# A change to a kernel

A Trainium2 kernel in raw Bass. Each change is traced through the code before it is run; then its result is given, and at the end why.

## The inputs

From the reference program:

~~~python
kernel_name = 'mk_metaformer_d4_conv_nchw256_r4_b13ede'
~~~

The reference program's inputs, by name, type and shape:

~~~text
x: float32 [4, 64, 16, 16]
L0_conv_fc_w: float32 [64, 64]
L0_conv_fc_b: float32 [64]
L0_conv_dist_w: float32 [16, 64]
L0_conv_bn_gamma: float32 [64]
L0_conv_bn_beta: float32 [64]
L0_ffn_router_w: float32 [8, 64]
L0_ffn_w1: float32 [8, 682, 64]
L0_ffn_w2: float32 [8, 64, 682]
L0_ffn_w3: float32 [8, 682, 64]
L1_conv_Wq: float32 [64, 64]
L1_conv_Wk: float32 [16, 64]
L1_conv_Wv: float32 [16, 64]
L1_conv_gamma_q: float32 [64]
L1_conv_beta_q: float32 [64]
L1_conv_gamma_v: float32 [16]
L1_conv_beta_v: float32 [16]
L1_conv_pos_w: float32 [16, 1, 7, 7]
L1_conv_pos_b: float32 [16]
L1_ffn_Wr: float32 [64, 8]
L1_ffn_br: float32 [8]
L1_ffn_W1: float32 [8, 64, 128]
L1_ffn_b1: float32 [8, 128]
L1_ffn_W2: float32 [8, 128, 64]
L1_ffn_b2: float32 [8, 64]
L1_ffn_gamma: float32 [64]
L1_ffn_beta: float32 [64]
L2_conv_w_qkv: float32 [384, 64, 3, 3]
L2_conv_head_scale: float32 [8]
L2_conv_w_out: float32 [64, 128, 1, 1]
L2_conv_gamma: float32 [64]
L2_conv_beta: float32 [64]
L2_ffn_gate_w: float32 [64, 8]
L2_ffn_gate_b: float32 [8]
L2_ffn_w1: float32 [8, 64, 256]
L2_ffn_b1: float32 [8, 256]
L2_ffn_w2: float32 [8, 256, 64]
L2_ffn_b2: float32 [8, 64]
L3_conv_w_l: float32 [32, 64, 3, 3]
L3_conv_s_l: float32 [32]
L3_conv_o_l: float32 [32]
L3_conv_w_r: float32 [32, 64, 3, 3]
L3_conv_s_r: float32 [32]
L3_conv_o_r: float32 [32]
L3_conv_w_t: float32 [32, 64, 3, 3]
L3_conv_s_t: float32 [32]
L3_conv_o_t: float32 [32]
L3_conv_w_b: float32 [32, 64, 3, 3]
L3_conv_s_b: float32 [32]
L3_conv_o_b: float32 [32]
L3_conv_w2: float32 [64, 32, 3, 3]
L3_conv_s2: float32 [64]
L3_conv_o2: float32 [64]
L3_conv_w1: float32 [64, 64, 1, 1]
L3_conv_s1: float32 [64]
L3_conv_o1: float32 [64]
L3_ffn_W_gat: float32 [64, 16]
L3_ffn_att_src: float32 [4, 4]
L3_ffn_att_dst: float32 [4, 4]
L3_ffn_b_gat: float32 [16]
L3_ffn_ln_gamma: float32 [16]
L3_ffn_ln_beta: float32 [16]
L3_ffn_W1: float32 [4, 64, 128]
L3_ffn_b1: float32 [4, 128]
L3_ffn_W2: float32 [4, 128, 64]
L3_ffn_b2: float32 [4, 64]
L3_ffn_edge_index: int32 [2, 262144]
~~~

## The kernel

This version passes the check below. Parts that the changes do not touch are left out, as marked.

~~~python
from contextlib import ExitStack
import numpy as np
import concourse.bass as bass
from concourse import mybir
F32 = mybir.dt.float32
F32R = mybir.dt.float32r
F16 = mybir.dt.float16
I32 = mybir.dt.int32
ALU = mybir.AluOpType
ACT = mybir.ActivationFunctionType
AX = mybir.AxisListType
P = 128
C = 64
B, HH, WW = 4, 16, 16
N = HH * WW
T = B * N
NB = T // P
HALF = 512
# ... lines 19 to 21 left out
        self.sem, self.n, self.base = sem, 0, 0
# ... lines 23 to 31 left out
class Shared:
    def __init__(self, nc, ctx):
        self.nc, self.ctx, self.sems, self.norms, self.backs, self.pads = nc, ctx, {}, 0, 0, 0
        self.dve_step = Chain(self.sem("dve_step"))
        self.act_step = Chain(self.sem("act_step"))
        sb = lambda name, shape: ctx.enter_context(nc.sbuf_tensor(name, shape, F32))
# ... lines 38 to 41 left out
        self.stat = sb("stat", [P, 4, NB])
        self.XT = sb("XT", [C + 1, T])
        self.Y = sb("Y", [C, T])
        self.Y2 = sb("Y2", [P, HALF])
        self.ident = sb("ident", [P, P])
        self.PS = ctx.enter_context(nc.psum_tensor("PS", [P, 8, HALF], F32))
    def sem(self, name):
        if name not in self.sems:
            self.sems[name] = self.nc.alloc_semaphore(name)
        return self.sems[name]
    def retire(self):
        kept = ("dve_step", "act_step", "norm_", "y_", "padded_zero", "early_", "l3k_")
# ... lines 54 to 56 left out
def over(ap, shape):
    return ap.unsqueeze(2).broadcast_to(shape)
def norm_vector(v, m, eps):
    k = m.norms + 1
    do = lambda ins: m.dve_step(v, ins)
    var, dev, rdev = (m.stat[:, j, :] for j in range(1, 4))
# ... lines 63 to 69 left out
    v.tensor_scalar(var.unsqueeze(2), m.moments[:, :, 7:8], eps, None, ALU.add).then_inc(m.sem("norm_var"), 1)
    do(v.tensor_tensor(m.Xn[:], m.X[:], m.moments[:, :, 6:7].broadcast_to(full), ALU.subtract))
    v.wait_ge(m.sem("norm_dev"), k)
# ... lines 73 to 75 left out
def norm_scalar(a, m):
    k = m.norms + 1
    a.wait_ge(m.sem("norm_var"), k)
    a.activation(m.stat[:, 2, :], m.stat[:, 1, :], ACT.Sqrt).then_inc(m.sem("norm_dev"), 1)
    for h in range(2):
        a.wait_ge(m.sem("norm_turned"), 2 * (k - 1) + h + 1)
        a.copy(m.XT[0:C, h * HALF:(h + 1) * HALF], m.PS[0:C, h, :]).then_inc(m.sem("norm_xt"), 1)
def image_copy(eng, m, padded, b, low):
    src = m.PS[0:C, b // 2, (b % 2) * N:(b % 2 + 1) * N].rearrange("c (h w) -> c h w", h=HH)
    dst = padded[low * C:(low + 1) * C, b, 1 - low:1 - low + HH, 1:1 + WW]
    return eng.copy(dst, src) if b < 2 else eng.tensor_copy(dst, src)
def images_scalar(a, m, padded):
    k = m.norms + 1
    a.wait_ge(m.sem("norm_var"), k)
    a.activation(m.stat[:, 2, :], m.stat[:, 1, :], ACT.Sqrt).then_inc(m.sem("norm_dev"), 1)
    a.wait_ge(m.sem("padded_zero"), m.pads + 1)
    a.wait_ge(m.sem("norm_turned"), 2 * (k - 1) + 1)
    for b in range(2):
        for low in range(2):
            image_copy(a, m, padded, b, low).then_inc(m.sem("norm_first"), 1)
    a.copy(m.XT[0:C, 0:HALF], m.PS[0:C, 0, :]).then_inc(m.sem("norm_xt"), 1)
def images_vector(v, m, padded):
    k = m.norms + 1
    v.wait_ge(m.sem("padded_zero"), m.pads + 1)
    v.wait_ge(m.sem("norm_turned"), 2 * (k - 1) + 2)
    for b in range(2, B):
        for low in range(2):
            image_copy(v, m, padded, b, low).then_inc(m.sem("norm_second"), 1)
    v.tensor_copy(m.XT[0:C, HALF:T], m.PS[0:C, 1, :]).then_inc(m.sem("norm_xt"), 1)
def images_tensor(t, m):
    k = m.norms + 1
    t.wait_ge(m.sem("norm_out"), k)
    for j in range(NB):
        last = t.transpose(m.PS[0:C, j // 4, (j % 4) * P:(j % 4 + 1) * P], m.Xn[:, j, :], m.ident[:])
        if j % 4 == 3:
            last.then_inc(m.sem("norm_turned"), 1)
def image_wait(t, m, h):
    t.wait_ge(m.sem("norm_second" if h else "norm_first"), B * (m.pads + 1))
def turn_tensor(t, m):
    t.wait_ge(m.sem("norm_out"), m.norms + 1)
    for j in range(NB):
        last = t.transpose(m.PS[0:C, j // 4, (j % 4) * P:(j % 4 + 1) * P], m.Xn[:, j, :], m.ident[:])
        if j % 4 == 3:
            last.then_inc(m.sem("norm_turned"), 1)
def norm_tensor(t, m):
    turn_tensor(t, m)
    t.wait_ge(m.sem("norm_xt"), 2 * (m.norms + 1))
def high_scalar(a, m, xs):
    k = m.norms + 1
    a.wait_ge(m.sem("norm_var"), k)
    a.activation(m.stat[:, 2, :], m.stat[:, 1, :], ACT.Sqrt).then_inc(m.sem("norm_dev"), 1)
    for h in range(2):
        a.wait_ge(m.sem("norm_turned"), 2 * (k - 1) + h + 1)
        a.copy(xs[0:C, h * HALF:(h + 1) * HALF], m.PS[0:C, h, :]).then_inc(m.sem("norm_xt"), 1)
def low_vector(v, m, xs, h, sem):
    part = slice(h * HALF, (h + 1) * HALF)
    v.wait_ge(m.sem("norm_xt"), 2 * m.norms + h + 1)
    v.tensor_tensor(xs[C:2 * C, part], m.PS[0:C, h, :], xs[0:C, part], ALU.subtract).then_inc(sem, 1)
def back_tensor(t, m, stacked=False):
    t.wait_ge(m.sem("y_ready"), m.backs + 1)
    if stacked:
        for j in range(NB // 2):
            last = t.transpose(m.PS[:, 7, j * P:(j + 1) * P], m.Y2[:, j * P:(j + 1) * P], m.ident[:])
    else:
        for j in range(NB):
            last = t.transpose(m.PS[:, 7, j * C:(j + 1) * C], m.Y[:, j * P:(j + 1) * P], m.ident[0:C, 0:C])
# ... lines 142 to 151 left out
def batch_stats_vector(v, m, rows, src, stats, agg, eps, gamma, beta, scale, shift, tag):
    do = lambda ins: m.dve_step(v, ins)
    for j, s in enumerate(src):
        do(v.bn_stats(stats[0:rows, j, :], s))
    do(v.bn_aggr(agg[0:rows, 0:2], stats[0:rows, 0:len(src), :]))
# ... lines 157 to 161 left out
    v.tensor_tensor(shift, beta, agg[0:rows, 5:6], ALU.subtract).then_inc(m.sem(tag + "_affine"), 1)
    v.wait_ge(m.sem(tag + "_affine"), 1)
def batch_stats_scalar(a, m, rows, agg, tag):
    a.wait_ge(m.sem(tag + "_var"), 1)
    a.activation(agg[0:rows, 3:4], agg[0:rows, 2:3], ACT.Sqrt).then_inc(m.sem(tag + "_dev"), 1)
def softmax_vector(v, m, p, rows, blocks, mx, tag, k):
# ... lines 168 to 170 left out
    v.tensor_tensor(p, p, over(mx, shape), ALU.subtract).then_inc(m.sem(tag + "_less_max"), 1)
# ... lines 172 to 189 left out
def load_stage(nc, m, w):
    with ExitStack() as ctx:
# ... lines 192 to 195 left out
        def _(sp):
            sp.dma_start(m.ident[:], w["ident"]).then_inc(loaded, 16)
            sp.dma_start(xc[:].rearrange("c (b n) -> c b n", b=B), w["x"]).then_inc(loaded, 16)
            sp.dma_start(m.XT[C:C + 1, :], w["ones"]).then_inc(loaded, 16)
            sp.wait_ge(loaded, 48)
        @block.tensor
        def _(t):
            t.wait_ge(loaded, 48)
            for j in range(NB):
                last = t.transpose(m.PS[:, 0, j * C:(j + 1) * C], xc[:, j * P:(j + 1) * P], m.ident[0:C, 0:C])
# ... lines 206 to 210 left out
EMB, NEAR = 16, 24
FAR2 = float(np.nextafter(np.float32(100.0), np.float32(200.0)))
DIST_ROWS = 64 + EMB
def l0_conv_stage(nc, m, w, ew):
    k = m.norms + 1
    with ExitStack() as ctx:
        sb = lambda name, shape: ctx.enter_context(nc.sbuf_tensor("l0c_" + name, shape, F32))
        dist_w, fc_w, bn = sb("dist_w", [C, EMB]), sb("fc_w", [C + 1, C]), sb("bn", [C, 2])
# ... lines 219 to 228 left out
        S = lambda name: m.sem("l0c_" + name)
# ... lines 230 to 232 left out
        def _(sp):
            sp.dma_start(dist_w[:], w["l0_dist_w"]).then_inc(S("w"), 16)
            sp.dma_start(fc_w[:], w["l0_fc_w"]).then_inc(S("w"), 16)
            sp.dma_start(bn[:], w["l0_bn"]).then_inc(S("w"), 16)
# ... lines 237 to 239 left out
        def _(g):
            ew.ready(g)
            for k, buf in enumerate((left, right)):
# ... lines 243 to 251 left out
        def _(a):
            norm_scalar(a, m)
            for h in range(2):
                half = slice(h * HALF, (h + 1) * HALF)
# ... lines 256 to 258 left out
                a.copy(right[0:EMB, half], m.PS[0:EMB, h, :]).then_inc(S("rows"), 1)
                a.mul(left[0:EMB, half], m.PS[0:EMB, h, :], 2.0).then_inc(S("rows"), 1)
                a.activation(left[32:32 + EMB, half], m.PS[0:EMB, h, :], ACT.Square).then_inc(S("rows"), 1)
                a.activation(right[64:64 + EMB, half], m.PS[0:EMB, h, :], ACT.Square).then_inc(S("rows"), 1)
            a.wait_ge(S("lin"), 1)
            a.copy(lin[:, :, 0:C], m.PS[:, 6, :].rearrange("p (n c) -> p n c", n=NB)).then_inc(S("lin_sb"), 1)
            for b in range(B):
                a.wait_ge(S("inc_turned"), b + 1)
                a.copy(incT[:, 2 * b:2 * b + 2, :], m.PS[:, 2 + b, :].rearrange("p (a n) -> p a n", a=2)).then_inc(S("incT"), 1)
            batch_stats_scalar(a, m, C, agg, "l0c_bn")
            a.activation(agg[:, 7:8], m.ident[0:C, 0:1], ACT.Silu).then_inc(S("table"), 1)
            a.wait_ge(S("rdev"), 1)
            a.activation(aff[:, 0:1], bn[:, 0:1], ACT.Copy, scale=agg[:, 4:5]).then_inc(S("scale"), 1)
# ... lines 272 to 274 left out
            a.activation(aff[:, 1:2], agg[:, 5:6], ACT.Identity, bias=bn[:, 1:2], scale=-1.0).then_inc(S("scale"), 1)
# ... lines 276 to 280 left out
        def _(t):
            norm_tensor(t, m)
            t.wait_ge(S("w"), 48)
            for h in range(2):
                t.matmul(m.PS[0:EMB, h, :], dist_w[:], m.XT[0:C, h * HALF:(h + 1) * HALF], start=True, stop=True).then_inc(S("emb"), 1)
# ... lines 286 to 298 left out
            t.transpose(m.PS[:, 7, 0:P], m.ident[:], m.ident[:]).then_inc(S("eye"), 1)
# ... lines 300 to 337 left out
        def _(v):
# ... lines 339 to 343 left out
            def nearest(b):
# ... lines 345 to 347 left out
                for r in range(NEAR // 8):
                    src = near if r == 0 else work
# ... lines 350 to 404 left out
HP = -(-HID // -(-HID // P))
HT = [(j * HP, min(HP, HID - j * HP)) for j in range(-(-HID // HP))]
RAWS = 2
RING0, HIDS, LAG = 3, 6, 4
class L0Weights:
    def __init__(self, nc, ctx, m):
        sb = lambda name, shape, dt=F32: ctx.enter_context(nc.sbuf_tensor("l0w_" + name, shape, dt))
        self.m = m
        self.hi, self.lo = sb("hi", [2 * C, E0, 2, HID], F32R), sb("lo", [2 * C, E0, 2, HID], F32R)
# ... lines 414 to 417 left out
        sb = lambda name, shape: ctx.enter_context(nc.sbuf_tensor("l0w_" + name, shape, F32))
        self.raw = [sb(f"raw{s}", [2 * C, 2, HID]) for s in range(RAWS)]
        self.w2 = sb("w2", [P, E0, len(HT), C])
    def sem(self, name):
        return self.m.sem("early_" + name)
    def load(self, sp, w):
        S, full, tail = self.sem, HT[:-1], HT[-1]
        sp.wait_ge(S("w2_zero"), 1)
        for e in range(E0):
            if e >= RAWS:
                sp.wait_ge(S("split"), e - RAWS + 1)
            for k, name in enumerate(("l0_w1", "l0_w3")):
                for r in range(2):
                    sp.dma_start(self.raw[e % RAWS][r * C:(r + 1) * C, k, :], w[name][e]).then_inc(S(f"raw{e % RAWS}"), 16)
# ... lines 432 to 440 left out
    def split(self, g):
        S = self.sem
        for e in range(E0):
            raw, hi, lo = self.raw[e % RAWS], self.hi[:, e], self.lo[:, e]
            g.wait_ge(S(f"raw{e % RAWS}"), 64 * (e // RAWS + 1))
            g.tensor_tensor(hi, raw[:], self.zeros[:].unsqueeze(2).broadcast_to([2 * C, 2, HID]), ALU.add).then_inc(S("hi"), 1)
            g.wait_ge(S("hi"), 2 * e + 1)
            g.tensor_tensor(lo, raw[:], hi, ALU.subtract).then_inc(S("split"), 1)
            w2, high, low = self.w2[0:HP, e], self.w2p[0:HP, e, :, 0:C], self.w2p[0:HP, e, :, C:2 * C]
            g.wait_ge(S(f"w2_{e}"), 32)
            g.tensor_tensor(high, w2, self.zeros[0:HP, 0:1].unsqueeze(2).broadcast_to([HP, len(HT), C]), ALU.add).then_inc(S("hi"), 1)
            g.wait_ge(S("hi"), 2 * e + 2)
            g.tensor_tensor(low, w2, high, ALU.subtract).then_inc(S("split2"), 1)
def l0_ffn_stage(nc, m, w, ew):
    with ExitStack() as ctx:
        sb = lambda name, shape, dt=F32: ctx.enter_context(nc.sbuf_tensor("l0f_" + name, shape, dt))
# ... lines 457 to 465 left out
        S = lambda name: m.sem("l0f_" + name)
# ... lines 467 to 483 left out
        def _(g):
            def add(e, h):
                g.wait_ge(S("part"), 2 * e + h + 1)
                if e == 0:
                    g.tensor_tensor(acc[:, h, :], part[:, h, :], ew.zeros[:, 0:1].broadcast_to([P, HALF]), ALU.add).then_inc(S("acc"), 1)
# ... lines 489 to 491 left out
            for q, (e, h, j) in enumerate(steps):
                k = HT[j][1]
                if not by_dve[q]:
# ... lines 495 to 497 left out
                    g.tensor_tensor(hid_lo[0:k, q % HIDS, :], hid[0:k, q % HIDS, :], hid_hi[0:k, q % HIDS, :], ALU.subtract).then_inc(S("low_pool"), 1)
# ... lines 499 to 561 left out
        def _(a):
            norm_scalar(a, m)
            a.wait_ge(m.sem("norm_xt"), 2 * m.norms + 2)
# ... lines 565 to 568 left out
            def high(q):
# ... lines 570 to 595 left out
        def _(v):
# ... lines 597 to 627 left out
            v.tensor_tensor(fold[:], m.ident[:, 0:C], m.ident[:, C:2 * C], ALU.add).then_inc(S("fold"), 1)
            norm_vector(v, m, 1e-5)
            v.wait_ge(S("xs"), 1)
            v.tensor_tensor(xs[C:2 * C, :], m.XT[0:C, :], xs[0:C, :], ALU.subtract).then_inc(S("xs"), 1)
# ... lines 632 to 635 left out
            for r, (kind, at) in enumerate(slots[1:], 1):
# ... lines 637 to 642 left out
                elif kind == "gate":
# ... lines 644 to 651 left out
                    if at == E0 - 1:
                        for h, done in enumerate((S("acc"), m.sem("y_ready"))):
                            v.wait_ge(S("acc"), 2 * (E0 - 1) + h)
                            v.tensor_tensor(acc[:, h, :], acc[:, h, :], part[:, h, :], ALU.add).then_inc(done, 1)
                else:
# ... lines 657 to 662 left out
                    if at and by_dve[at - 1]:
# ... lines 664 to 666 left out
                        v.tensor_tensor(hid_lo[0:kb, b % HIDS, :], hid[0:kb, b % HIDS, :], hid_hi[0:kb, b % HIDS, :], ALU.subtract).then_inc(S("low_dve"), 1)
# ... lines 668 to 674 left out
def l1_conv_stage(nc, m, w):
    with ExitStack() as ctx:
        sb = lambda name, shape, dt=F32: ctx.enter_context(nc.sbuf_tensor("l1c_" + name, shape, dt))
        raw7, raw = sb("raw7", [2 * C, VD]), sb("raw", [2 * C, 7, P])
        hi7, lo7, hi, lo = sb("hi7", [2 * C, VD], F32R), sb("lo7", [2 * C, VD], F32R), sb("hi", [2 * C, 7, P], F32R), sb("lo", [2 * C, 7, P], F32R)
# ... lines 680 to 693 left out
        S = lambda name: m.sem("l1c_" + name)
        rows_of = lambda j: VD if j == 0 else P
        bank = lambda j: 2 + 2 * (j % 3)
# ... lines 697 to 699 left out
        def _(sp):
            for k in range(2):
                half = slice(k * C, (k + 1) * C)
                sp.dma_start(raw7[half], w["l1_wv7"]).then_inc(S("raw7"), 16)
                sp.dma_start(raw[half, 0:2, :], w["l1_wv"]).then_inc(S("raw"), 16)
                sp.dma_start(raw[half, 2:6, :], w["l1_wq"]).then_inc(S("raw"), 16)
                sp.dma_start(raw[half, 6, :], w["l1_wk"]).then_inc(S("raw"), 16)
            for dst, src in ((bn6[:, 0:2, :], "l1_bnv"), (bn6[:, 2:6, :], "l1_bnq"), (bn7[:, 0, :], "l1_bnv7")):
                sp.dma_start(dst, w[src]).then_inc(S("bn"), 16)
            for dst, src in ((pos_w, "l1_pos_w"), (pos_b, "l1_pos_b"), (pick, "l1_pick")):
                sp.dma_start(dst[:], w[src]).then_inc(S("w"), 16)
            sp.wait_ge(S("vimg"), B)
            for r in range(R1):
                sp.dma_start(vrow[r * VD:(r + 1) * VD], vimg[:, :, r:r + HH, :]).then_inc(S("vrow"), 16)
        @block.gpsimd
        def _(g):
# ... lines 716 to 720 left out
            for k, (whole, high, low) in enumerate(((raw7[:], hi7[:], lo7[:]), (raw[:, 0:2, :], hi[:, 0:2, :], lo[:, 0:2, :]))):
                if k == 1:
                    g.wait_ge(S("raw"), 96)
                nothing = zeros[:, 0:1] if k == 0 else zeros[:, 0:1].unsqueeze(2)
                g.tensor_tensor(high, whole, nothing.broadcast_to(whole.shape), ALU.add).then_inc(S("hi"), 1)
                g.wait_ge(S("hi"), k + 1)
                g.tensor_tensor(low, whole, high, ALU.subtract).then_inc(S("split"), 1)
            g.wait_ge(S("high"), 1)
            g.tensor_tensor(lo[:, 2:7, :], raw[:, 2:7, :], hi[:, 2:7, :], ALU.subtract).then_inc(S("split"), 1)
        @block.tensor
        def _(t):
# ... lines 732 to 759 left out
            for j in range(7):
                t.wait_ge(S("split"), 1 if j == 0 else 2 if j < 3 else 3)
                if j == 3:
                    project(0, P, (hi[:, 6, :], lo[:, 6, :])).then_inc(S("key"), 1)
# ... lines 764 to 766 left out
                project(bank(j), rows_of(j), (hi7[:], lo7[:]) if j == 0 else (hi[:, j - 1, :], lo[:, j - 1, :])).then_inc(S("proj"), 1)
# ... lines 768 to 777 left out
        def _(a):
            high_scalar(a, m, xs)
            a.wait_ge(S("raw"), 96)
            a.copy(hi[:, 2:7, :], raw[:, 2:7, :]).then_inc(S("high"), 1)
            def take(j):
                a.wait_ge(S("proj"), j + 1)
                a.copy(proj[:, j - 1, :].rearrange("p (k f) -> p k f", k=2), m.PS[:, bank(j):bank(j) + 2, :]).then_inc(S("taken"), 1)
            def deviations(part, tag):
                a.wait_ge(S(tag + "_var"), 1)
                a.activation(part[:, :, 3:4], part[:, :, 2:3], ACT.Sqrt).then_inc(S(tag + "_dev"), 1)
# ... lines 788 to 823 left out
        def _(v):
# ... lines 825 to 828 left out
            v.wait_ge(S("bn"), 48)
            def statistics(j, agg):
# ... lines 831 to 835 left out
                for h in range(2):
                    src = proj[:, j - 1, h * HALF:(h + 1) * HALF] if j else m.PS[0:rows, bank(0) + h, :]
# ... lines 838 to 840 left out
            def affine(agg, aff, bn, tag):
# ... lines 842 to 847 left out
                v.tensor_tensor(aff[:, :, 1:2], bn[:, :, 1:2], agg[:, :, 5:6], ALU.subtract).then_inc(S(tag + "_affine"), 1)
# ... lines 849 to 884 left out
def l1_ffn_stage(nc, m, w, codes):
    with ExitStack() as ctx:
        sb = lambda name, shape, dt=F32: ctx.enter_context(nc.sbuf_tensor("l1f_" + name, shape, dt))
        wr, br = sb("wr", [C, E1]), sb("br", [B, E1])
        raw, b1 = sb("raw", [2 * C, E1, F1]), sb("b1", [F1, E1])
        hi, lo = sb("hi", [2 * C, E1, F1], F32R), sb("lo", [2 * C, E1, F1], F32R)
# ... lines 891 to 905 left out
        S = lambda name: m.sem("l1f_" + name)
        codes.packing(nc, ctx)
        nw = 8
        bank = lambda j: (2, 3, 1, 7)[j % 4]
# ... lines 910 to 912 left out
        def _(sp):
            for k in range(2):
                sp.dma_start(raw[k * C:(k + 1) * C, :, :], w["l1_w1"]).then_inc(S("raw"), 16)
            for dst, src in ((wr, "l1_wr"), (br, "l1_br"), (b1, "l1_b1"), (w2, "l1_w2"), (b2, "l1_b2"),
                             (lnw, "l1_ln"), (pickb, "pick4"), (ones, "ones4")):
                sp.dma_start(dst[:], w[src]).then_inc(S("w"), 16)
            codes.load(sp, w)
        @block.gpsimd
        def _(g):
# ... lines 922 to 924 left out
            g.wait_ge(S("raw"), 32)
            for k in range(2):
                part = slice(k * E1 // 2, (k + 1) * E1 // 2)
                shape = [2 * C, E1 // 2, F1]
                g.tensor_tensor(hi[:, part, :], raw[:, part, :], zeros[:, 0:1].unsqueeze(2).broadcast_to(shape), ALU.add).then_inc(S("hi"), 1)
                g.wait_ge(S("hi"), k + 1)
                g.tensor_tensor(lo[:, part, :], raw[:, part, :], hi[:, part, :], ALU.subtract).then_inc(S("split"), 1)
        @block.tensor
        def _(t):
            def up(j):
# ... lines 935 to 938 left out
                for part in (hi, lo):
                    last = t.matmul(m.PS[:, bank(j), :], part[:, e, :], xs[:, h * HALF:(h + 1) * HALF], start=(part is hi), stop=(part is lo))
# ... lines 941 to 953 left out
            t.transpose(m.PS[0:E1, 4, 0:B], rt[:, 0, 0:E1], m.ident[0:B, 0:B])
# ... lines 955 to 964 left out
            for j, (h, e) in enumerate(steps):
# ... lines 966 to 972 left out
        def _(a):
            def gelu(j):
                h, e = steps[j]
                a.wait_ge(S("up"), j + 1)
                a.activation(hid[:, j, :], m.PS[:, bank(j), :], ACT.Gelu, bias=b1[:, e:e + 1]).then_inc(S("hid"), 1)
            norm_scalar(a, m)
            a.wait_ge(m.sem("norm_xt"), 2 * m.norms + 2)
            a.copy(xs[0:C, :], m.XT[0:C, :]).then_inc(S("xs"), 1)
# ... lines 981 to 985 left out
            a.copy(gateT[:], m.PS[0:E1, 4, 0:B]).then_inc(S("gateT"), 1)
            a.wait_ge(S("b2g"), 1)
            m.act_step(a, a.copy(b2g[:], m.PS[:, 6, 0:B // 2]))
# ... lines 989 to 995 left out
            a.activation(m.stat[:, 2, :], m.stat[:, 1, :], ACT.Sqrt).then_inc(S("dev"), 1)
        @block.vector
        def _(v):
# ... lines 999 to 1001 left out
            v.wait_ge(m.sem("norm_xt"), 2 * m.norms + 2)
            do(v.tensor_reduce(mean[:], m.XT[0:C, :].rearrange("c (b n) -> c b n", b=B), AX.X, ALU.add))
            v.tensor_scalar(mean[:], mean[:], 1.0 / N, None, ALU.mult).then_inc(S("mean"), 1)
            v.wait_ge(S("xs"), 1)
            v.tensor_tensor(xs[C:2 * C, :], m.XT[0:C, :], xs[0:C, :], ALU.subtract).then_inc(S("xs"), 1)
# ... lines 1007 to 1021 left out
            v.tensor_tensor(rt[:, 0, 0:E1], rt[:, 0, 0:E1], mx[:].broadcast_to([B, E1]), ALU.subtract).then_inc(S("less_top"), 1)
# ... lines 1023 to 1034 left out
            mean8, var8, dev8, rdev8 = (m.stat[:, j, :] for j in range(4))
            full = [P, NB, C]
            turned, view = turned_result(m, True)
            do(v.tensor_tensor(view(R), view(m.Xn), turned, ALU.add))
            do(v.tensor_reduce(mean8, R[:], AX.X, ALU.add))
            do(v.tensor_scalar(mean8, mean8, 1.0 / C, None, ALU.mult))
            do(v.tensor_tensor(R[:], R[:], over(mean8, full), ALU.subtract))
# ... lines 1042 to 1047 left out
            do(v.tensor_tensor(R[:], R[:], lnw[:, 0:1, :].broadcast_to(full), ALU.mult))
            do(v.tensor_tensor(R[:], R[:], lnw[:, 1:2, :].broadcast_to(full), ALU.add))
            do(v.tensor_tensor(m.X[:], m.X[:], R[:], ALU.add))
    m.norms += 1
    m.backs += 1
HEADS2, D2 = 8, 16
INNER2 = HEADS2 * D2
PADH, PADW = HH + 2, WW + 2
TAPS = [(dy, dx) for dy in range(3) for dx in range(3)]
PAIRS = [(dy, dx) for dy in (0, 2) for dx in range(3)]
QUAD = 32
# ... lines 1059 to 1065 stand in the diff
        far = sb("far", [P, HEADS2, 2 * N])
# ... lines 1067 to 1074 stand in the diff
        root, root_hi, root_b = sb("root", [P, 2, T]), sb("root_hi", [P, 2, T], F32R), sb("root_b", [P, 2, T])
# ... lines 1076 to 1081 stand in the diff
        S = lambda name: m.sem("l2c_" + name)
        nw = 6 + 16
        quads = [(p, b) for p in range(2) for b in range(B)]
        n = 2 * len(quads)
        head_of = lambda r, p: 2 * r + p
# ... lines 1087 to 1097 stand in the diff
            for p in range(2):
                for r in range(4):
                    g = head_of(r, p)
                    rows = slice(QUAD * r, QUAD * (r + 1))
                    sp.dma_start(same[:, p, rows], w["head"][:, g, 0:QUAD]).then_inc(S("w"), 16)
# ... lines 1103 to 1123 stand in the diff
                t.wait_ge(S("squares"), x + 1)
                if c >= 2:
                    t.wait_ge(S("root"), c - 1)
                if c == 1:
                    t.wait_ge(S("rz"), 1)
                for h in range(2):
# ... lines 1130 to 1139 stand in the diff
                r, p = g // 2, g % 2
                for j in range(2):
                    last = t.matmul(m.PS[QUAD * r:QUAD * (r + 1), 5, p * N:(p + 1) * N], ones[:], pb[:, g, j * N:(j + 1) * N],
                                    start=(j == 0), stop=(j == 1), tile_position=(0, QUAD * r))
# ... lines 1144 to 1156 stand in the diff
            def sums(u):
                p, b = quads[u // 2]
                t.wait_ge(S("norms"), 3 + p)
                if u:
                    t.wait_ge(S("log"), u)
                else:
                    t.wait_ge(S("root"), 4)
                for z in range(2):
                    for r in (2 * (u % 2), 2 * (u % 2) + 1):
                        rows = slice(QUAD * r, QUAD * r + 4)
                        at = b * N + z * P
                        last = t.matmul(m.PS[:, 4 + r % 2, z * N:(z + 1) * N], norms[0][rows, p, at:at + P], norms[1][rows, p, b * N:(b + 1) * N],
                                        start=True, stop=True, tile_position=(QUAD * r, 0))
                last.then_inc(S("den"), 1)
            def scores(k):
# ... lines 1172 to 1177 left out
                for z in range(2):
                    for r in range(4):
                        rows = slice(QUAD * r, QUAD * (r + 1))
# ... lines 1181 to 1198 left out
            for j in range(NB):
                last = t.transpose(m.PS[:, 6 + j // 4, (j % 4) * P:(j % 4 + 1) * P], vc[:, j * P:(j + 1) * P], m.ident[:])
# ... lines 1201 to 1207 left out
                if k:
                    values(k - 1)
                if 2 * k + 4 < n:
                    sums(2 * k + 4)
            values(len(quads) - 1)
            t.wait_ge(S("log"), n)
            for h in range(2):
                t.wait_ge(S("o"), len(quads) - 2 + 2 * h)
                for p in range(2):
                    last = t.matmul(m.PS[0:C, 4 + h, :], wo[:, p, :], o[:, p, h * HALF:(h + 1) * HALF], start=(p == 0), stop=(p == 1))
                last.then_inc(S("out"), 1)
# ... lines 1219 to 1225 stand in the diff
            for g in range(HEADS2):
                a.activation(pb[:, g], far[:, g], ACT.Exp).then_inc(S("pb"), 1)
            flat = lambda x: x.rearrange("p (k f) -> p k f", k=2)
            a.wait_ge(S("conv"), 2)
            a.activation(flat(k2[:]), m.PS[:, 2:4, :], ACT.Square).then_inc(S("squares"), 1)
            for p in range(2):
                a.activation(flat(kz[:, p, :]), m.PS[:, 2:4, :], ACT.Copy, scale=parity[:, p:p + 1]).then_inc(S("k_done"), 1)
            a.wait_ge(S("ones"), 2)
            def root_of(c):
                x, p = roots[c]
                a.wait_ge(S("sums"), c + 1)
                if c >= 2:
                    a.wait_ge(S("norms"), c - 1)
                a.activation(flat(root[:, c % 2, :]), m.PS[:, root_bank(c):root_bank(c) + 2, :], ACT.Sqrt, bias=smooth[:, 0:1]).then_inc(S("root"), 1)
                a.wait_ge(S("root"), c + 1)
                a.copy(root_hi[:, c % 2, :], root[:, c % 2, :]).then_inc(S("root_hi"), 1)
# ... lines 1242 to 1244 left out
            a.activation(flat(q2[:]), m.PS[:, 0:2, :], ACT.Square).then_inc(S("squares"), 1)
# ... lines 1246 to 1248 left out
            def log(u):
                a.wait_ge(S("den"), u + 1)
                if u >= R:
                    a.wait_ge(S("wgt"), u - R + 1)
                a.activation(den[:, u % R], m.PS[:, 4:6, :], ACT.Ln, bias=smooth[:, 0:1]).then_inc(S("log"), 1)
            def weight(u):
# ... lines 1255 to 1257 left out
                a.activation(wgt[:, u % W], den[:, u % R], ACT.Exp).then_inc(S("wgt"), 1)
# ... lines 1259 to 1262 left out
                if u + 3 < n:
                    log(u + 3)
            batch_stats_scalar(a, m, C, agg, "l2c_bn")
            a.wait_ge(m.sem("l2c_bn_affine"), 1)
            for h in range(2):
                ins = a.activation(m.Y[:, h * HALF:(h + 1) * HALF], m.PS[0:C, 4 + h, :], ACT.Relu, bias=aff[0:C, 1:2], scale=aff[0:C, 0:1])
                ins.then_inc(m.sem("y_ready"), 1) if h else m.act_step(a, ins)
        @block.vector
        def _(v):
            do = lambda ins: m.dve_step(v, ins)
            v.memset(ones[:], 1.0).then_inc(S("ones"), 1)
# ... lines 1274 to 1280 stand in the diff
            do(v.tensor_scalar(hs[:], hs[:], 0.4 - 0.003, 0.003, ALU.mult, ALU.add))
            do(v.tensor_tensor(hs[:], hs[:], hs[:], ALU.mult))
            do(v.tensor_scalar(hs[:], hs[:], -2.0, None, ALU.mult))
            do(v.reciprocal(hs[:], hs[:]))
            for g in range(HEADS2):
                v.tensor_scalar(far[:, g], dis[:], hs[:, g:g + 1], None, ALU.mult).then_inc(S("far"), 1)
            for x in range(2):
                high = (row[:, 0:2], row[:, 0:3:2])[x]
                low = (row[:, 2:4], row[:, 1:4:2])[x]
                do(v.tensor_tensor(sign[:, x, 1:2], low[:, 0:1], low[:, 1:2], ALU.add))
                do(v.tensor_tensor(sign[:, x, 0:1], high[:, 0:1], high[:, 1:2], ALU.add))
                do(v.tensor_tensor(sign[:, x, 0:1], sign[:, x, 0:1], sign[:, x, 1:2], ALU.subtract))
# ... lines 1293 to 1296 left out
            def split_rows(c):
                x, p = roots[c]
                v.wait_ge(S("root"), c + 1)
                if c >= 2:
                    v.wait_ge(S("norms"), c - 1)
                do(v.tensor_scalar(root_b[:, c % 2, :], root[:, c % 2, :], sign[:, x, 1:2], None, ALU.mult))
                v.wait_ge(S("root_hi"), c + 1)
                v.scalar_tensor_tensor(out=norms[x][:, p, :], in0=root_hi[:, c % 2, :], scalar=sign[:, x, 0:1], in1=root_b[:, c % 2, :],
                                       op0=ALU.mult, op1=ALU.add).then_inc(S("norms"), 1)
# ... lines 1306 to 1339 left out
            batch_stats_vector(v, m, C, [m.PS[0:C, 4, :], m.PS[0:C, 5, :]], stats, agg, 1e-5,
                               bn[0:C, 0:1], bn[0:C, 1:2], aff[0:C, 0:1], aff[0:C, 1:2], "l2c_bn")
            back_vector(v, m)
    m.norms += 1
    m.backs += 1
    m.pads += 1
# ... lines 1346 to 1348 left out
def l2_ffn_stage(nc, m, w, codes):
    with ExitStack() as ctx:
        sb = lambda name, shape, dt=F32: ctx.enter_context(nc.sbuf_tensor("l2f_" + name, shape, dt))
        gw = sb("gw", [C + 1, E2])
        raw, w2, b1, b2 = sb("raw", [2 * C, E2, F2]), sb("w2", [P, E2, 2, C]), sb("b1", [P, E2, 2]), sb("b2", [E2, C])
        hi, lo = sb("hi", [2 * C, E2, F2], F32R), sb("lo", [2 * C, E2, F2], F32R)
# ... lines 1355 to 1365 left out
        S = lambda name: m.sem("l2f_" + name)
# ... lines 1367 to 1369 left out
        rows = lambda h: slice(h * C, (h + 1) * C)
        half = lambda h: slice(h * HALF, (h + 1) * HALF)
# ... lines 1372 to 1377 left out
        def _(sp):
            for dst, src in ((gw, "l2_gw"), (b1, "l2_b1")):
                sp.dma_start(dst[:], w[src]).then_inc(S("w_first"), 16)
            for r in range(2):
                sp.dma_start(raw[r * C:(r + 1) * C, :, :], w["l2_w1"]).then_inc(S("raw"), 16)
            for dst, src in ((w2, "l2_w2"), (b2, "l2_b2")):
                sp.dma_start(dst[:], w[src]).then_inc(S("w"), 16)
            sp.dma_start(pick32[:], w["sel16"][0:E2]).then_inc(S("pick32"), 16)
        @block.gpsimd
        def _(g):
# ... lines 1388 to 1391 left out
            for j, x in enumerate((0.0, 10000.0, -10000.0)):
                g.memset(fill[:, j:j + 1], x).then_inc(S("const"), 1)
            g.wait_ge(S("zeros"), 1)
            g.wait_ge(S("raw"), 32)
            for e in range(E2):
                g.tensor_tensor(hi[:, e, :], raw[:, e, :], zeros[:, 0:1].broadcast_to([2 * C, F2]), ALU.add).then_inc(S("hi"), 1)
                g.wait_ge(S("hi"), e + 1)
                g.tensor_tensor(lo[:, e, :], raw[:, e, :], hi[:, e, :], ALU.subtract).then_inc(S("split"), 1)
# ... lines 1400 to 1403 left out
        def _(t):
            norm_tensor(t, m)
            t.wait_ge(S("w_first"), 32)
            for j in range(NB):
                last = t.matmul(m.PS[:, 0, j * E2:(j + 1) * E2], m.XT[:, j * P:(j + 1) * P], gw[:], start=True, stop=True)
            last.then_inc(S("logits"), 1)
            def ups(p):
                for q in (2 * p, 2 * p + 1):
# ... lines 1412 to 1416 left out
                    for part in (hi, lo):
# ... lines 1418 to 1437 left out
            for p in range(pairs):
# ... lines 1439 to 1441 left out
                if p == 4:
# ... lines 1443 to 1445 left out
                    last.then_inc(S("turned"), 1)
# ... lines 1447 to 1466 left out
        def _(a):
            norm_scalar(a, m)
            a.wait_ge(m.sem("norm_xt"), 2 * m.norms + 2)
            a.copy(xs[0:C, :], m.XT[0:C, :]).then_inc(S("xs"), 1)
            softmax_scalar(a, m, prob[:, :, 0:E2], "l2f", 1)
            a.wait_ge(S("w_first"), 32)
            for q, (e, j, h) in enumerate(steps):
# ... lines 1474 to 1477 left out
                if q == 8:
                    a.wait_ge(S("turned"), 1)
                    a.copy(probT[:].rearrange("e (k f) -> e k f", k=2), m.PS[0:E2, 0:2, :]).then_inc(S("probT"), 1)
                for e in mask_after.get(q, ()):
                    a.wait_ge(S("mask"), e + 1)
                    a.copy(wide[:, e, :], m.PS[:, e % 2, :]).then_inc(S("wide"), 1)
        @block.vector
        def _(v):
# ... lines 1486 to 1488 left out
            v.wait_ge(m.sem("norm_xt"), 2 * m.norms + 2)
            v.wait_ge(S("xs"), 1)
            v.tensor_tensor(xs[C:2 * C, :], m.XT[0:C, :], xs[0:C, :], ALU.subtract).then_inc(S("xs"), 1)
# ... lines 1492 to 1534 left out
AGO = 2
# ... lines 1536 to 1549 left out
class Codes:
    def __init__(self, nc, ctx, m):
        sb = lambda name, shape, dt=F32: ctx.enter_context(nc.sbuf_tensor("l3k_" + name, shape, dt))
# ... lines 1553 to 1565 left out
        sb = lambda name, shape, dt: ctx.enter_context(nc.sbuf_tensor("l3k_" + name, shape, dt))
# ... lines 1567 to 1570 left out
    def sem(self, name):
        return self.m.sem("l3k_" + name)
# ... lines 1573 to 1576 left out
        S, do, go, edge, code, key = self.sem, lambda ins: self.m.dve_step(v, ins), self.m.dve_step.go_on, self.edge, self.code, self.key
# ... lines 1578 to 1618 left out
    def hist_tensor(self, t, part):
        t.wait_ge(self.sem("hot"), 2 * FINE)
        high, low = (self.hot[:, x].rearrange("p d n -> p (d n)") for x in range(2))
# ... lines 1622 to 1626 left out
        S, do, go, m = self.sem, lambda ins: self.m.dve_step(v, ins), self.m.dve_step.go_on, self.m
# ... lines 1628 to 1635 left out
        S, do, go, m = self.sem, lambda ins: self.m.dve_step(v, ins), self.m.dve_step.go_on, self.m
# ... lines 1637 to 1654 left out
    def most_tensor(self, t):
        S, m = self.sem, self.m
# ... lines 1657 to 1662 left out
        t.transpose(m.PS[0:1, 7, P:2 * P], self.most[:, 1:2], m.ident[:]).then_inc(S("most_turned"), 1)
    def rounds_vector(self, v):
        S, do, m, top, rounds = self.sem, lambda ins: self.m.dve_step(v, ins), self.m, self.top, self.rounds
# ... lines 1666 to 1673 left out
def l3_conv(nc, m, w, codes):
    with ExitStack() as ctx:
        sb = lambda name, shape: ctx.enter_context(nc.sbuf_tensor("l3c_" + name, shape, F32))
        w4, w2, w1 = sb("w4", [P, len(PAIRS), P]), sb("w2", [P, 9, C]), sb("w1", [C, C])
        so4, so = sb("so4", [P, 2]), sb("so", [P, 4])
        xp, pp = sb("xp", [P, B, PADH, PADW]), sb("pp", [P, B, PADH, PADW])
# ... lines 1680 to 1682 left out
        S = lambda name: m.sem("l3c_" + name)
# ... lines 1684 to 1697 left out
        def _(sp):
            for dst, src in ((w4, "l3_w4"), (w2, "l3_w2"), (w1, "l3_w1"), (so4, "l3_so4"), (keep, "keep")):
                sp.dma_start(dst[:], w[src]).then_inc(S("w"), 16)
# ... lines 1701 to 1703 left out
        def _(g):
            g.memset(xp[:], 0.0).then_inc(m.sem("padded_zero"), 1)
            g.wait_ge(m.sem("padded_zero"), m.pads + 1)
# ... lines 1707 to 1718 left out
            t.wait_ge(m.sem("norm_xt"), 2 * (m.norms + 1))
# ... lines 1720 to 1755 left out
        def _(v):
# ... lines 1757 to 1762 left out
            for h in range(2):
                half = slice(h * HALF, (h + 1) * HALF)
# ... lines 1765 to 1798 left out
def l3_edges(nc, m, w, codes, countT, r):
    with ExitStack() as ctx:
        sb = lambda name, shape, dt=F32: ctx.enter_context(nc.sbuf_tensor("l3e_" + name, shape, dt))
# ... lines 1802 to 1815 left out
        S = lambda name: m.sem("l3e_" + name)
# ... lines 1817 to 1830 left out
        def _(g):
# ... lines 1832 to 1839 left out
            for s in range(SEGS - 1):
                for h in range(2):
                    half = slice(h * HALF, (h + 1) * HALF)
# ... lines 1843 to 1845 left out
        def _(v):
# ... lines 1847 to 1933 left out
            for h in range(2):
                half = slice(h * HALF, (h + 1) * HALF)
# ... lines 1936 to 1952 left out
        def _(t):
# ... lines 1954 to 1963 left out
            def segment(s):
                bank = lambda h: m.PS[:, 2 * (s % AGO) + h, :]
# ... lines 1966 to 2052 left out
        sb = lambda name, shape, dt=F32: ctx.enter_context(nc.sbuf_tensor("l3r_" + name, shape, dt))
# ... lines 2054 to 2056 left out
        self.adT, self.hi, self.pair = sb("adT", [16, T], F32R), sb("hi", [P, NB, 8], F32R), sb("pair", [P, NB, 16])
        self.hf, self.ad = sb("hf", [P, NB, HEADS3, QUAD]), sb("ad", [P, NB, 8])
        self.low, self.neg = sb("low", [P, NB, HEADS3]), sb("neg", [P, NB, HEADS3])
# ... lines 2060 to 2070 left out
def l3_attend(nc, m, w, ctx, countT, r, out):
    sb = lambda name, shape: ctx.enter_context(nc.sbuf_tensor("l3f_" + name, shape, F32))
# ... lines 2073 to 2075 left out
    hf, ad, low, neg, top, plain, adT, pair, pick16, vecs = r.hf, r.ad, r.low, r.neg, r.top, r.plain, r.adT, r.pair, r.pick16, r.vecs
# ... lines 2077 to 2082 left out
    earlier, xo = sb("earlier", [P, E3, E3]), sb("xo", [C, T])
# ... lines 2084 to 2087 left out
    S = lambda name: m.sem("l3f_" + name)
# ... lines 2089 to 2097 left out
        for dst, src in ((w2[:], w["l3_fw2"]), (b2[:], w["l3_fb2"].unsqueeze(0))):
# ... lines 2099 to 2231 left out
        def turn(i, u, last=False):
# ... lines 2233 to 2314 left out
    for j, (dy, dx) in enumerate(PAIRS):
        for low in range(2):
# ... lines 2317 to 2319 left out
def layout(i):
# ... lines 2321 to 2367 left out
    wo = np.zeros((2, 4, QUAD, C), f)
# ... lines 2369 to 2377 left out
    dy, dx = (yy[:, None] - yy[None]) / f(HH), (xx[:, None] - xx[None]) / f(WW)
# ... lines 2379 to 2411 left out
~~~

## The check

Each version is built for the chip and then run in the instruction-level simulator with its race detector on. The run must end, and the outputs must be finite and agree with the reference within bounds. A version can fail by a data race, a semaphore race, a deadlock, NaN or inf, wrong values, a read of memory that it has not written, or a refusal by the build. The simulator fills memory that was never written with NaN and refuses most reads of bytes that still belong to an earlier tile.

## Change 1, to the kernel above

~~~diff
--- before.py
+++ after.py
@@ -1059,7 +1059,8 @@
 def l2_conv_stage(nc, m, w, codes):
     with ExitStack() as ctx:
         sb = lambda name, shape, dt=F32: ctx.enter_context(nc.sbuf_tensor("l2c_" + name, shape, dt))
-        wqkv, wo, bn = sb("wqkv", [P, len(PAIRS), 3, P]), sb("wo", [P, 2, C]), sb("bn", [P, 2])
+        hi = sb("hi", [P, 3, 9, P], F32R)
+        wo, bn = sb("wo", [P, 2, C]), sb("bn", [P, 2])
         hs, parity = sb("hs", [P, HEADS2]), sb("parity", [P, 2])
         same = sb("same", [P, 2, P])
         dis = sb("dis", [P, 2 * N])
@@ -1067,8 +1068,10 @@
         pb = sb("pb", [P, HEADS2, 2 * N])
         ones, smooth = sb("ones", [P, QUAD]), sb("smooth", [P, 1])
         rz = sb("rz", [P, 2, N])
-        xp = sb("xp", [P, B, PADH, PADW])
-        q, q2, k2 = sb("q", [P, T]), sb("q2", [P, T]), sb("k2", [P, T])
+        xp = sb("xp", [P, B, PADH, PADW], F32R)
+        blank = sb("blank", [P, 2])
+        q, k2, lo_v = sb("q", [P, T]), sb("k2", [P, T]), sb("lo", [C, 9, P], F32R)
+        q2 = k2
         kz = sb("kz", [P, 2, T])
         vc, vt = sb("vc", [P, T]), sb("vt", [P, NB, HEADS2, QUAD])
         row, sign = sb("row", [P, 4]), sb("sign", [P, 2, 2])
@@ -1076,6 +1079,9 @@
         norms = [sb("kn", [P, 2, T], F32R), sb("qn", [P, 2, T], F32R)]
         R, W = 4, 2
         den, wgt, att = sb("den", [P, R, 2, 2 * N]), sb("wgt", [P, W, 2, 2 * N]), sb("att", [P, R, 2, 2 * N])
+        raw = den[:].rearrange("p r z n -> p (r z n)")[:, 0:27 * P].rearrange("p (z t o) -> p z t o", z=3, t=9)
+        room = lambda x: x[0:C].rearrange("p x n -> p (x n)")[:, 0:9 * P].rearrange("p (t o) -> p t o", t=9)
+        lo = (room(norms[1]), room(root_hi), lo_v[:])
         codes.kept = att[:].rearrange("p r z n -> p (r z n)")[:, 0:PER]
         o = root_b
         stats, agg, aff = sb("stats", [P, 2, 6]), sb("agg", [P, 8]), sb("aff", [P, 2])
@@ -1087,11 +1093,15 @@
         heads = lambda x, u: x[:, head_of(2 * (u % 2), quads[u // 2][0]):head_of(2 * (u % 2) + 1, quads[u // 2][0]) + 1:2, :]
         roots = [(x, p) for x in range(2) for p in range(2)]
         root_bank = lambda c: (6, 4)[c % 2]
+        turned = lambda b: m.PS[0:C, b // 2, (b % 2) * N:(b % 2 + 1) * N].rearrange("c (h w) -> c h w", h=HH)
         block = ctx.enter_context(nc.Block())
         @block.sync
         def _(sp):
             for z in (1, 0, 2):
-                sp.dma_start(wqkv[:, :, z, :], w["l2_wqkv"][:, :, z, :]).then_inc(S(f"w_conv{z}"), 16)
+                for half in range(2):
+                    for dy in range(3):
+                        src = w["l2_wqkv"][(dy % 2) * C:(dy % 2 + 1) * C, 3 * (dy // 2):3 * (dy // 2) + 3, z, :]
+                        sp.dma_start(raw[half * C:(half + 1) * C, z, 3 * dy:3 * dy + 3, :], src).then_inc(S(f"w_conv{z}"), 16)
             for dst, src in ((hs, "l2_hs"), (dis, "dis"), (parity, "parity")):
                 sp.dma_start(dst[:], w[src]).then_inc(S("w_first"), 16)
             sp.dma_start(bn[:], w["l2_bn"]).then_inc(S("w"), 16)
@@ -1103,21 +1113,29 @@
                     sp.dma_start(wo[rows, p, :], w["l2_wo"][QUAD * (g % 4):QUAD * (g % 4 + 1), g // 4, :]).then_inc(S("w"), 16)
         @block.gpsimd
         def _(g_):
-            g_.memset(xp[:], 0.0).then_inc(m.sem("padded_zero"), 1)
+            g_.memset(blank[:], 0.0).then_inc(S("blank"), 1)
+            g_.wait_ge(S("blank"), 1)
+            g_.tensor_copy(xp[:].rearrange("p b h w -> p (b h w)"), blank[:, 0:1].broadcast_to([P, B * PADH * PADW])).then_inc(m.sem("padded_zero"), 1)
             g_.wait_ge(m.sem("padded_zero"), m.pads + 1)
             g_.memset(vt[:], 0.0).then_inc(S("vt_zero"), 1)
             g_.wait_ge(S("vt_zero"), 1)
+            for j, z in enumerate((1, 0, 2)):
+                g_.wait_ge(S("high"), j + 1)
+                g_.tensor_tensor(lo[z], raw[0:C, z], hi[0:C, z], ALU.subtract).then_inc(S("low"), 1)
             g_.wait_ge(S("far"), HEADS2)
             for u in range(n):
                 g_.wait_ge(S("log"), u + 1)
                 g_.tensor_tensor(den[:, u % R], heads(far, u), den[:, u % R], ALU.subtract).then_inc(S("exponent"), 1)
         @block.tensor
         def _(t):
-            images_tensor(t, m)
+            turn_tensor(t, m)
             def conv(z, h, bank):
-                for j, (dy, dx) in enumerate(PAIRS):
-                    last = t.matmul(m.PS[:, bank, :], wqkv[:, j, z, :], xp[:, 2 * h:2 * h + 2, dy:dy + HH, dx:dx + WW],
-                                    start=(j == 0), stop=(j == len(PAIRS) - 1))
+                images = slice(2 * h, 2 * h + 2)
+                for j, (dy, dx) in enumerate(TAPS):
+                    t.matmul(m.PS[:, bank, :], hi[:, z, j, :], xp[:, images, dy:dy + HH, dx:dx + WW], start=(j == 0), stop=False)
+                t.wait_ge(S("low"), 1 + (1, 0, 2).index(z))
+                for j, (dy, dx) in enumerate(TAPS):
+                    last = t.matmul(m.PS[:, bank, :], lo[z][:, j, :], xp[0:C, images, dy:dy + HH, dx:dx + WW], start=False, stop=(j == len(TAPS) - 1))
                 last.then_inc(S("conv"), 1)
             def norm_rows(c):
                 x, p = roots[c]
@@ -1130,10 +1148,10 @@
                     last = t.matmul(m.PS[:, root_bank(c) + h, :], same[:, p, :], (k2, q2)[x][:, h * HALF:(h + 1) * HALF], start=True, stop=True)
                 last.then_inc(S("sums"), 1)
             for h in range(2):
-                image_wait(t, m, h)
-                t.wait_ge(S("w_conv1"), 16)
+                t.wait_ge(S("image_high"), 2 * h + 2)
+                t.wait_ge(S("image_low"), 2 * h + 2)
+                t.wait_ge(S("high"), 1)
                 conv(1, h, 2 + h)
-            t.wait_ge(m.sem("norm_xt"), 2 * (m.norms + 1))
             t.wait_ge(S("pb"), HEADS2)
             t.wait_ge(S("ones"), 1)
             for g in range(HEADS2):
@@ -1144,13 +1162,13 @@
             last.then_inc(S("z"), 1)
             t.wait_ge(S("w"), 16 * (1 + 16))
             norm_rows(0)
-            t.wait_ge(S("w_conv0"), 16)
+            t.wait_ge(S("high"), 2)
             conv(0, 0, 0)
             norm_rows(1)
             conv(0, 1, 1)
             norm_rows(2)
             t.wait_ge(S("k_done"), 2)
-            t.wait_ge(S("w_conv2"), 16)
+            t.wait_ge(S("high"), 3)
             conv(2, 0, 2)
             norm_rows(3)
             conv(2, 1, 3)
@@ -1219,7 +1237,23 @@
             back_tensor(t, m)
         @block.scalar
         def _(a):
-            images_scalar(a, m, xp)
+            k = m.norms + 1
+            a.wait_ge(m.sem("norm_var"), k)
+            a.activation(m.stat[:, 2, :], m.stat[:, 1, :], ACT.Sqrt).then_inc(m.sem("norm_dev"), 1)
+            def round_high(z):
+                a.wait_ge(S(f"w_conv{z}"), 96)
+                a.copy(hi[:, z], raw[:, z]).then_inc(S("high"), 1)
+            round_high(1)
+            a.wait_ge(m.sem("padded_zero"), m.pads + 1)
+            for b in range(B):
+                if b % 2 == 0:
+                    a.wait_ge(m.sem("norm_turned"), 2 * (k - 1) + b // 2 + 1)
+                a.copy(xp[0:C, b, 1:1 + HH, 1:1 + WW], turned(b)).then_inc(S("image_high"), 1)
+                if b % 2:
+                    a.wait_ge(S("image_high"), b + 1)
+                    a.copy(m.XT[0:1, 0:1], m.ident[0:1, 0:1]).then_inc(m.sem("norm_xt"), 1)
+            round_high(0)
+            round_high(2)
             a.wait_ge(S("w_first"), 48)
             a.activation(hs[:], hs[:], ACT.Exp, scale=-1.0).then_inc(S("minus_exp"), 1)
             a.wait_ge(S("far"), HEADS2)
@@ -1274,7 +1308,10 @@
             v.memset(smooth[:], 1e-4).then_inc(S("ones"), 1)
             do(v.tensor_reduce(row[:], m.ident[:].rearrange("p (r j) -> p j r", r=4)[:, 0:4, :], AX.X, ALU.add))
             norm_vector(v, m, 1e-6)
-            images_vector(v, m, xp)
+            v.wait_ge(m.sem("padded_zero"), m.pads + 1)
+            for b in range(B):
+                v.wait_ge(S("image_high"), b + 1)
+                v.tensor_tensor(xp[C:2 * C, b, 1:1 + HH, 1:1 + WW], turned(b), xp[0:C, b, 1:1 + HH, 1:1 + WW], ALU.subtract).then_inc(S("image_low"), 1)
             v.wait_ge(S("minus_exp"), 1)
             do(v.tensor_scalar(hs[:], hs[:], 1.0, None, ALU.add))
             do(v.reciprocal(hs[:], hs[:]))
~~~

### Trace

1. The hunks in order, all within `l2_conv_stage`.
 - Hunk 1: `wqkv` goes; `hi` [P, 3, 9, P] F32R arrives.
 - Hunk 2: `xp` becomes F32R; `blank` and `lo_v` arrive; `q2 = k2`.
 - Hunk 3: views `raw` over `den`, and `lo` over `norms[1]`, `root_hi` and `lo_v`.
 - Hunk 4: the `turned(b)` view of PSUM banks 0 and 1; six DMAs per z on `w_conv{z}`.
 - Hunk 5: a Pool copy zeroes `xp`; Pool forms `lo`; `turn_tensor` replaces `images_tensor`; `conv` runs 9+9 taps.
 - Hunks 6 and 7: new PE waits on `image_high`, `image_low` and `high`; the `norm_xt` and `image_wait` waits go.
 - Hunk 8: `images_scalar` is replaced by inline code.
 - Hunk 9: `images_vector` is replaced by `image_low` subtractions.

2. Space. `hi` adds 3·9·128·4 = 13824 bytes, `lo_v` 4608 and `blank` 8; `wqkv` frees 6·3·128·4 = 9216 and `q2` frees 4096. Growth is 5128 bytes per partition. The stage total cannot be formed from the printed lines.

3. Weight views. `raw` needs 27·128 = 3456 words of the 4·2·512 = 4096 in `den`. Each `room` needs 1152 words of 2·1024. Both fit. The DMA for dy=0 takes source rows 0:64, pairs 0:3; dy=1 rows 64:128, pairs 0:3; dy=2 rows 0:64, pairs 3:6. In the old layout the lower half was the image shifted up by one row (`1 - low`), so it carried tap dy+1. The three choices match `TAPS` index 3·dy+dx. Source and destination are both [64, 3, 128].

4. Do the weight waits count right? Six DMAs of 16 give 96 per z, and `a.wait_ge(S(f"w_conv{z}"), 96)` waits for the complete total, which the Trainium skill (DMA: Bandwidth & Descriptors) requires before data counts as landed. `high` rises in order 1, 0, 2, and Pool's loop uses that same order with `j + 1`. Closed.

5. Does `raw` survive until read? The first overwrite of `den` is `log(0)`, behind `S("den")` 1. That comes from `sums(0)`, which waits `S("root")` 4, and root 4 needs `sums` 4 from `norm_rows(3)`. On PE that follows `conv(2, 0, 2)`, which waited `low` 3. Pool's last read of `raw` is therefore over, and the ACT reads precede `high` 3. Closed.

6. Does `lo` survive? For z=1 it lies in `root_hi`, first overwritten in `root_of(0)` after `a.wait_ge(S("conv"), 2)`, so both K convolutions are done. For z=0 it lies in `norms[1]`, written by `split_rows(2)` behind `root` 3, hence behind `norm_rows(2)`, which follows `conv(0, 1, 1)` on PE. Matmuls complete in program order by the TensorE page of the Trainium skill. `lo_v` is private. Closed.

7. `q2 = k2`: `norm_rows(0)` and `norm_rows(1)` read `k2`, and both precede `conv(0, 1, 1)`. The Square into `q2` reads banks 0 and 1, so it must follow the fourth `conv` increment. The line holding that wait is left out (1242-1244); the unchanged read of bank 1 needs it already.

8. Operands. `hi`, `lo` and `xp` are written as F32R by ACT copy, DVE subtract or Pool ops, the forms used by `l1_conv_stage`. The memset of an F32R tile is avoided through `blank`, whose own memset is waited on. `xp` borders come from the Pool copy behind `padded_zero`, which ACT and DVE both await. Arithmetic: hi·(x_hi+x_lo) + lo·x_hi omits only lo·x_lo. One group per bank has one `start`. No fault here.

9. PSUM reads. ACT copies b=0 and increments `image_high` to 1, then copies b=1 with no new wait. DVE wakes at 1 and reads `turned(0)`. ACT on columns 256:512 and DVE on 0:256 are both in bank 0, partitions 0:64, unordered. The same occurs in bank 1 for b=2 and 3. The PSUM page of the Trainium skill says ScalarE-read with VectorE-read on one bank and quadrant raises a collision on silicon. The bytes are disjoint and only read, so no memory dependency is broken. Whether the check's detector counts a read pair is not settled by the printed lines. This is a possible fault.

10. The dummy XT copies: at b=1 ACT waits `image_high` 2, copies, and increments `norm_xt`; at b=3 it waits 4, which follows the first dummy copy in ACT order. `norm_xt` still gains 2. `norm_turned` gains 2 and the ACT waits are 2(k-1)+1 and +2. PE waits `image_high` 4 and `image_low` 4 before reaching bank 0 with `conv(0, 0, 0)`, and `conv(0, 1, 1)` into bank 1 comes later still. Closed.

11. Which counters went with the removed helpers? `images_scalar` gave `norm_first` 2·2 = 4 increments and `images_vector` gave `norm_second` 4. The new code gives neither any, yet `m.pads += 1` at the end of the stage stands unchanged. The consumer is `t.wait_ge(m.sem("norm_second" if h else "norm_first"), B * (m.pads + 1))`, a running total tied to `m.pads`, and `retire` lists "norm_" among the kept names.

12. Is there a later consumer? `l3_conv` builds `xp` [P, B, PADH, PADW] with `w4` [P, len(PAIRS), P], the doubled image layout. It increments `padded_zero` and waits `m.pads + 1`, and its PE has a bare `t.wait_ge(m.sem("norm_xt"), 2 * (m.norms + 1))`, the shape the old `l2_conv_stage` had after its `image_wait` loop. `norm_tensor` would contain that wait already. The calls themselves are in left-out lines (1707-1718, 1720-1755, 1757-1762), so this is an inference. The helpers also stay defined though `l2_conv_stage` no longer uses them.

13. Counts if `l3_conv` uses them: `m.pads` is 1 on entry, so the h=0 wait asks for `norm_first` ≥ 8. Before, the l2 stage gave 4 and l3 gave 4, total 8. After, only l3's 4 arrive. PE would wait for ever at 4 of 8, and `norm_second` stalls the same way.

14. Weighing: the l2 stage itself is ordered and its arithmetic sound. The read-read bank overlap in step 9 would be met earlier but is a fault only if reads are paired by the detector. The lost increments in steps 11 to 13 are schedule-independent once `l3_conv` calls `image_wait`, which its visible structure strongly suggests. The forecast is a hang in `l3_conv`, with the PSUM bank overlap second.

Verdict before the run: it deadlocks (chance of passing: 27 in 100).

### Result

The version failed with a data race.

~~~text
PsumBankConflict: PSUM bank conflict (core 0): DVE READ(PS) and the earlier Activation READ(PS) both use PSUM bank 0, partitions 0-31, and nothing orders them: the earlier instruction is Activation instruction #304 and engine DVE is only synchronized with Activation instructions through #303.
Prior Instruction I-4361 : ACT TensorCopy out=[dt.float32r@l2c_xp_set+343:[[1296, 64], [18, 16], [1, 16]]] in=[dt.float32@PS_set+256:[[4096, 64], [1, 256]]]  update:S[l2c_image_high]++1
Current Instruction I-4540 : DVE TensorTensor wait:S[l2c_image_high]>=1 out=[dt.float32r@l2c_xp_set+82963:[[1296, 64], [18, 16], [1, 16]]] in=[dt.float32@PS_set:[[4096, 64], [1, 256]], dt.float32r@l2c_xp_set+19:[[1296, 64], [18, 16], [1, 16]]] op=AluOpType.subtract  update:S[l2c_image_low]++1
~~~

## Trying a fix

Step 9 found it: ACT I-4361 reads bank 0 at +256 for b=1, while DVE I-4540 waits only `l2c_image_high` ≥ 1 for b=0. DVE must wait for both copies of the bank. Steps 11 to 13 name a further fault: `norm_first` and `norm_second` each lack four increments.

~~~diff
--- before.py
+++ after.py
@@ -1149,6 +1149,6 @@
                 last.then_inc(S("sums"), 1)
             for h in range(2):
-                t.wait_ge(S("image_high"), 2 * h + 2)
-                t.wait_ge(S("image_low"), 2 * h + 2)
+                t.wait_ge(m.sem("norm_first"), B * m.pads + 2 * h + 2)
+                t.wait_ge(m.sem("norm_second"), B * m.pads + 2 * h + 2)
                 t.wait_ge(S("high"), 1)
                 conv(1, h, 2 + h)
@@ -1249,7 +1249,7 @@
                 if b % 2 == 0:
                     a.wait_ge(m.sem("norm_turned"), 2 * (k - 1) + b // 2 + 1)
-                a.copy(xp[0:C, b, 1:1 + HH, 1:1 + WW], turned(b)).then_inc(S("image_high"), 1)
+                a.copy(xp[0:C, b, 1:1 + HH, 1:1 + WW], turned(b)).then_inc(m.sem("norm_first"), 1)
                 if b % 2:
-                    a.wait_ge(S("image_high"), b + 1)
+                    a.wait_ge(m.sem("norm_first"), B * m.pads + b + 1)
                     a.copy(m.XT[0:1, 0:1], m.ident[0:1, 0:1]).then_inc(m.sem("norm_xt"), 1)
             round_high(0)
@@ -1311,6 +1311,6 @@
             v.wait_ge(m.sem("padded_zero"), m.pads + 1)
             for b in range(B):
-                v.wait_ge(S("image_high"), b + 1)
-                v.tensor_tensor(xp[C:2 * C, b, 1:1 + HH, 1:1 + WW], turned(b), xp[0:C, b, 1:1 + HH, 1:1 + WW], ALU.subtract).then_inc(S("image_low"), 1)
+                v.wait_ge(m.sem("norm_first"), B * m.pads + 2 * (b // 2) + 2)
+                v.tensor_tensor(xp[C:2 * C, b, 1:1 + HH, 1:1 + WW], turned(b), xp[0:C, b, 1:1 + HH, 1:1 + WW], ALU.subtract).then_inc(m.sem("norm_second"), 1)
             v.wait_ge(S("minus_exp"), 1)
             do(v.tensor_scalar(hs[:], hs[:], 1.0, None, ALU.add))
~~~

DVE now reads bank 0 after count 2 and bank 1 after count 4, when ACT has left each bank. ACT and DVE each give four increments, so both running totals match the old helpers and `B * m.pads` carries the base; a likely `image_wait` in `l3_conv` then gets its eight. The remaining risk is an unrelated fault that the first one hid, in space already allocated, overlaid views or left-out waits; that seems less likely than a pass. Chance of passing: 80 in 100.

The patched version passed the check.

The pass confirms that DVE's waits for counts 2 and 4 order the reads of each bank; the patched version was not run on a chip. The patch cures the fault and gives up DVE's start on a bank's first image while ACT copies its second. The rename to `norm_first` and `norm_second` rests on left-out lines of `l3_conv` and was not tested alone.

## Why change 1 failed

The rule is in the PSUM page of the Trainium skill: two engines on one bank and quadrant need ordering, reads against reads and disjoint columns included. Before the change the helpers split PSUM by engine. `image_copy` took bank `b // 2`, and `images_scalar` (with its XT copy) kept to bank 0 on ACT while `images_vector` kept to bank 1 on DVE.

A chip is harmed if the reads overlap: that page measured ScalarE-read with VectorE-read raising `PSUM_COLLISION`, with colliding readers mostly getting wrong data.

The trace in hindsight. Step 9 named the exact pair and the right rule, then called it only "a possible fault", because it took as unsettled whether the detector counts a read pair. Step 14 ranked it below the hang though it "would be met earlier". Step 14 is also false where it says that "the l2 stage itself is ordered", since the two reads of step 9 are not, and where it makes the overlap a fault only if the detector pairs reads, since the page cited in step 9 makes it a fault on a chip. The assumption left unchecked was that a read pair might not count. The check's list as printed names "a data race" and does not mention PSUM banks, but the cited page says reads against reads are included, and nothing printed orders ACT's b=1 copy with DVE's b=0 read. The fault was therefore certain if the check enforces that page's rule on ordering, and the message shows that it does.

Steps 11 and 12 hold that the l2 stage stops adding 4 to each of `norm_first` and `norm_second` while `m.pads` still rises. That hang was not seen in a run, and `l3_conv`'s call is not printed. The patched version restores both totals, so its pass does not show whether the hang was there. The 5128 bytes of step 2 hold.

To carry over. When a change makes ScalarE and VectorE both read PSUM that was split between them by bank, check that wherever both touch the same bank and 32-partition quadrant, each access of one engine is ordered before or after each access of the other, even for reads of disjoint columns; a wait for each single image alone does not do this when two images share a bank.
